# A change to a kernel

A Trainium2 kernel in raw Bass. Each change is traced through the code before it is run; then its result is given, and at the end why.

## The inputs

From the reference program:

~~~python
kernel_name = 'mk_rec_standalone_d1_rec_r8_7b5d07'
_drawn_inputs = setup_inputs
def setup_inputs(seed: int=0):
    np.random.seed(seed)
    _w = jnp.asarray
    def _rec_inputs():
        import jax
        import jax.numpy as jnp
        _rk = jax.random.key(seed)
        r_padded_embeddings = -0.000161372 + 0.999968 * jax.random.normal(jax.random.fold_in(_rk, 1), (512, 200, 128), jnp.float32)
        r_lengths = jax.random.randint(jax.random.fold_in(_rk, 2), (512,), 1, 200, jnp.int32)
        return (r_padded_embeddings, r_lengths)
    r_padded_embeddings, r_lengths = _rec_inputs()
    def _L0_rec_setup():
        import jax, jax.numpy as jnp
        import numpy as np
        LN_EPS = 1e-05
        key = jax.random.key(seed)
        k1, k2, k3 = jax.random.split(key, 3)
        B, L, D = (512, 200, 128)
        padded_embeddings = jax.random.normal(k1, (B, L, D), dtype=jnp.float32)
        lengths = jnp.maximum(jax.random.randint(k2, (B,), 0, L), 1).astype(jnp.int64)
        w_att = jax.random.normal(k3, (D,), dtype=jnp.float32) * (1.0 / np.sqrt(D))
        b_att = jnp.zeros((1,), dtype=jnp.float32)
        ln_gamma = jnp.ones((D,), dtype=jnp.float32)
        ln_beta = jnp.zeros((D,), dtype=jnp.float32)
        return {'padded_embeddings': padded_embeddings, 'lengths': lengths, 'w_att': w_att, 'b_att': b_att, 'ln_gamma': ln_gamma, 'ln_beta': ln_beta}
    _L0_rec_all = _L0_rec_setup()
    _L0_rec_in = {k: v for k, v in _L0_rec_all.items() if k in ('w_att', 'b_att', 'ln_gamma', 'ln_beta')}
    del _L0_rec_all
    return {'r_padded_embeddings': r_padded_embeddings, 'r_lengths': r_lengths, 'L0_rec_w_att': _L0_rec_in['w_att'], 'L0_rec_b_att': _L0_rec_in['b_att'], 'L0_rec_ln_gamma': _L0_rec_in['ln_gamma'], 'L0_rec_ln_beta': _L0_rec_in['ln_beta']}
def setup_inputs(seed=0):
    import zlib
    import numpy as np
    out = dict(_drawn_inputs(seed))
    spreads = {'L0_rec_ln_gamma': (1.0, 0.2), 'L0_rec_ln_beta': (0.0, 0.1)}
    factors = {}
    for name, (base, spread) in spreads.items():
        noise = np.random.default_rng([zlib.crc32(name.encode()), seed]).standard_normal(out[name].shape)
        drawn = base * np.exp(spread * noise) if base else spread * noise
        out[name] = jnp.asarray(drawn.astype(out[name].dtype))
    for name, factor in factors.items():
        out[name] = (out[name] * factor).astype(out[name].dtype)
    return out
~~~

## The kernel

This version passes the check below. Lines that stand in the diff are not repeated here, as marked.

~~~python
from contextlib import ExitStack
import concourse.bass as bass
from concourse import mybir
ALU = mybir.AluOpType
ACT = mybir.ActivationFunctionType
AX_X = mybir.AxisListType.X
F32 = mybir.dt.float32
I32 = mybir.dt.int32
P = 128
LN_EPS = 1e-5
MASKED = -3.0e38
def attention_pool_layernorm(nc, x, lengths, w_att, b_att, ln_gamma, ln_beta, out):
    B, L, D = x.shape
    SEGS = 8
    ROWS = L // SEGS
    TB = P // SEGS
    TILES = B // TB
    PB = 2 * TB
    GROUPS = P // PB
    SLOTS = 2 * GROUPS
    ROUNDS = TILES // SLOTS
    BUFS = 4
    QUAD = 32
    LAST, LAST_ROUND = TILES - 1, ROUNDS - 1
    LAST_PAIR = TILES // 2 - 1
# ... lines 26 to 44 stand in the diff
    len_tiles = lengths.rearrange("(t b) -> t b", b=TB)
    with ExitStack() as ctx:
        def sb(name, shape, dt=F32):
            return ctx.enter_context(nc.sbuf_tensor(name, shape, dt))
        def psum(name, shape):
            return ctx.enter_context(nc.psum_tensor(name, shape, F32))
# ... lines 51 to 60 stand in the diff
        len_i = sb("len_i", [TILES, TB], I32)
        len_f = sb("len_f", [TILES, TB])
# ... lines 63 to 73 stand in the diff
        seg_max = sb("seg_max", [P, 2, QUAD])
        turned = sb("turned", [P, 2, QUAD])
        neg_batch_max = sb("neg_batch_max", [P, 2, QUAD // SEGS])
        neg_max = sb("neg_max", [P, 2, QUAD])
        probs = sb("probs", [P, BUFS, ROWS])
        seg_sum = sb("seg_sum", [P, BUFS])
        weights = sb("weights", [P, BUFS, ROWS, PB])
        partial = sb("partial", [P, 2, D])
        raw = sb("raw", [P, ROUNDS, D])
        stats = sb("stats", [P, 6])
        mean_var = sb("mean_var", [P, 2])
        var = sb("var", [P, ROUNDS])
        eps_z2 = sb("eps_z2", [P, ROUNDS])
        std = sb("std", [P, ROUNDS])
# ... lines 88 to 103 stand in the diff
        setup_step = sem("setup_step")
# ... lines 105 to 112 stand in the diff
        masked_ready = sem("masked_ready")
        seg_max_ready = sem("seg_max_ready")
        turned_ready = sem("turned_ready")
        batch_max_ready = sem("batch_max_ready")
        neg_max_ready = sem("neg_max_ready")
        probs_ready = sem("probs_ready")
        weights_ready = sem("weights_ready")
        end_weights_ready = sem("end_weights_ready")
        tiles_summed = sem("tiles_summed")
        partial_copied = sem("partial_copied")
        raw_summed = sem("raw_summed")
        z_summed = sem("z_summed")
        raw_copied = sem("raw_copied")
        stats_ready = sem("stats_ready")
        mean_var_ready = sem("mean_var_ready")
        eps_z2_ready = sem("eps_z2_ready")
        std_ready = sem("std_ready")
        rstd_ready = sem("rstd_ready")
        var_ready = sem("var_ready")
        scaled_ready = sem("scaled_ready")
        result_ready = sem("result_ready")
# ... lines 134 to 155 stand in the diff
            sp.dma_start(out_rounds[:, LAST_ROUND, :], result[:, LAST_ROUND, :]).then_inc(out_written, 16)
            sp.wait_ge(out_written, 2 * 16)
        @block.gpsimd
        def _(pool):
            pool.memset(ident[:, :], 1.0).then_inc(select_step, 1)
            pool.memset(sel[:, :], 1.0).then_inc(select_step, 1)
            pool.wait_ge(select_step, 2)
            pool.affine_select(out=ident[:, :], in_=ident[:, :], compare_op=ALU.is_equal, fill=0.0, base=0,
                               pattern=[[-1, P]], channel_multiplier=1).then_inc(consts_made, 1)
            pool.affine_select(out=sel[:, :], in_=sel[:, :], compare_op=ALU.is_ge, fill=0.0, base=SEGS * TB,
                               pattern=[[-SEGS, 3 * TB]], channel_multiplier=1).then_inc(select_step, 1)
            pool.wait_ge(select_step, 3)
            pool.affine_select(out=sel[:, :], in_=sel[:, :], compare_op=ALU.is_ge, fill=0.0,
                               base=SEGS - 1 - SEGS * TB,
                               pattern=[[SEGS, 3 * TB]], channel_multiplier=-1).then_inc(consts_made, 1)
            pool.iota(pos[:, :], pattern=[[1, ROWS]], base=0, channel_multiplier=ROWS,
                      allow_small_or_imprecise_dtypes=True).then_inc(consts_made, 1)
            pool.iota(len_off[:, :], pattern=[[L, TB]], base=0, channel_multiplier=0,
                      allow_small_or_imprecise_dtypes=True).then_inc(consts_made, 1)
            pool.memset(seg_max[:, :, :], 0.0).then_inc(zeros_written, 1)
            for b in range(BUFS):
                other = (1 - b % 2) * TB
# ... lines 178 to 257 stand in the diff
                    act.wait_ge(mean_var_ready, ROUNDS)
                    variance = mean_var[:, 1:2]
                else:
                    act.wait_ge(var_ready, g + 1)
                    variance = var[:, g:g + 1]
                act.activation(std[:, g:g + 1], variance, ACT.Sqrt,
                               bias=eps_z2[:, g:g + 1]).then_inc(std_ready, 1)
# ... lines 265 to 317 stand in the diff
                dve.wait_ge(len_landed, 16)
                dve.tensor_copy(len_f[:, :], len_i[:, :]).then_inc(setup_step, 1)
                dve.wait_ge(setup_step, 2)
                dve.tensor_tensor(len_end[:, :], len_f[:, :], len_off[:, :], ALU.add).then_inc(setup_step, 1)
                dve.wait_ge(setup_step, 3)
                dve.tensor_copy(len_exp[:, :, :],
# ... lines 324 to 374 stand in the diff
                              ).then_inc(neg_max_ready, 1)
            CHAIN = (mask, segment_max, turn, across_segments, turn_back)
            def read_raw(g):
# ... lines 378 to 388 stand in the diff
                dve.reciprocal(rstd[:, lo:hi], std[:, lo:hi]).then_inc(rstd_ready, 1)
# ... lines 390 to 432 stand in the diff
            dve.tensor_tensor(
                weights[:, b, DVE_SPREAD:ROWS, half * TB:(half + 1) * TB],
# ... lines 435 to 449 stand in the diff
def kernel(**inputs):
    import numpy as _np
    import concourse.bacc as _bacc
    from concourse import mybir as _mybir
    from concourse.bass_utils import run_bass_kernel_spmd as _run
    nc = _bacc.Bacc("TRN2", target_bir_lowering=False, num_devices=1)
    arrays, args = {}, []
    for name in _INS:
        a = _np.ascontiguousarray(inputs[name])
        arrays[f"in_{name}_dram"] = a
        args.append(nc.dram_tensor(f"in_{name}_dram", a.shape, _mybir.dt.from_np(a.dtype), kind="ExternalInput").ap())
    B, _, D = inputs['r_padded_embeddings'].shape
    args.append(nc.dram_tensor("out_dram", (B, D), _mybir.dt.float32, kind="ExternalOutput").ap())
    attention_pool_layernorm(nc, *args)
    r = _run(nc, [arrays], core_ids=[0])
    return r.results[0]["out_dram"]
~~~

## The check

Each version is built for the chip and then run in the instruction-level simulator with its race detector on. The run must end, and the outputs must be finite and agree with the reference within bounds. A version can fail by a data race, a semaphore race, a deadlock, NaN or inf, wrong values, a read of memory that it has not written, or a refusal by the build. The simulator fills memory that was never written with NaN and refuses most reads of bytes that still belong to an earlier tile.

## Change 1, to the kernel above

~~~diff
--- before.py
+++ after.py
@@ -26,19 +26,33 @@
     FIRST_LOADS = ((0, 8), (8, 17), (17, ROWS))
     LOADS = ((0, ROWS),)
     LAST_LOADS = ((0, 8), (8, 17), (17, 22), (22, ROWS))
-    POOL_PARTS = (((3, 8), (8, 12)), ((3, 8), (8, 12)))
-    LAST_PARTS = ((3, 8), (8, 12))
+    POOL_PARTS = ((3, 8), (8, 12))
     POOL_FIRST, POOL_ROWS = 3, 9
     DVE_SPREAD = 9
-    def loads_of(t):
-        return FIRST_LOADS if t == 0 else LAST_LOADS if t == LAST else LOADS
-    def pool_parts(t):
-        return LAST_PARTS if t == LAST else POOL_PARTS[t % 2]
-    def load_with(t, j):
-        return [k for k, (lo, hi) in enumerate(loads_of(t)) if lo <= j < hi][0]
-    def dve_rows(t):
-        (lo, _), (_, hi) = pool_parts(t)[0], pool_parts(t)[-1]
-        return [j for j in range(ROWS) if not lo <= j < hi]
+    HEAD = 6
+    def tile(g, i):
+        return SLOTS * g + i
+    def pair_of(g, i):
+        return GROUPS * g + i // 2
+    def since(g, i, n):
+        return not isinstance(g, int) or tile(g, i) >= n
+    def is_first(g, i):
+        return isinstance(g, int) and tile(g, i) == 0
+    def is_last(g, i):
+        return isinstance(g, int) and tile(g, i) == LAST
+    def loads_of(g, i):
+        return FIRST_LOADS if is_first(g, i) else LAST_LOADS if is_last(g, i) else LOADS
+    def load_with(g, i, j):
+        return [k for k, (lo, hi) in enumerate(loads_of(g, i)) if lo <= j < hi][0]
+    DVE_ROWS = [j for j in range(ROWS) if not POOL_PARTS[0][0] <= j < POOL_PARTS[-1][1]]
+    def each_tile(eng, step):
+        for t in range(HEAD):
+            step(0, t)
+        with eng.Fori(0, LAST_ROUND) as g:
+            for i in range(HEAD, HEAD + SLOTS):
+                step(g, i)
+        for i in range(HEAD, SLOTS):
+            step(LAST_ROUND, i)
     assert L % SEGS == 0 and D == P and PB == 32 and TILES % SLOTS == 0 and SLOTS % BUFS == 0
     x_tiles = x.rearrange("(t b) (s j) d -> t (b s) (j d)", b=TB, s=SEGS)
     out_rounds = out.rearrange("(g p) d -> p g d", p=P)
@@ -51,10 +65,11 @@
         def sem(name):
             return ctx.enter_context(nc.semaphore(name))
         xs = [sb(f"x_slot{s}", [P, ROWS, D]) for s in range(SLOTS)]
+        ones = sb("ones", [1, P])
+        rows_in = sb("rows_in", [1, 3 * D + 1])
         w_rep = sb("w_rep", [P, D])
-        gamma_rep = sb("gamma_rep", [P, D])
-        beta_rep = sb("beta_rep", [P, D])
-        b_rep = sb("b_rep", [P, 1])
+        rest_rep = sb("rest_rep", [P, 2 * D + 1])
+        gamma_rep, beta_rep, b_rep = rest_rep[:, 0:D], rest_rep[:, D:2 * D], rest_rep[:, 2 * D:2 * D + 1]
         ident = sb("ident", [P, P])
         sel = sb("sel", [P, 3 * TB])
         fold = sb("fold", [P, PB])
@@ -63,11 +78,9 @@
         len_off = sb("len_off", [TILES, TB])
         len_end = sb("len_end", [TILES, TB])
         len_exp = sb("len_exp", [TILES, TB, SEGS])
-        len_p = sb("len_p", [P, TILES])
         pos = sb("pos", [P, ROWS])
         is_pad = sb("is_pad", [P, TILES, ROWS])
-        penalty = sb("penalty", [P, TILES, ROWS])
-        dve_prods = sb("dve_prods", [P, 2, ROWS, D])
+        dve_prods = sb("dve_prods", [P, 2, ROWS - POOL_ROWS, D])
         pool_prods = sb("pool_prods", [P, 2, POOL_ROWS, D])
         scores = sb("scores", [P, BUFS, ROWS])
         masked = sb("masked", [P, BUFS, ROWS])
@@ -88,16 +101,17 @@
         rstd = sb("rstd", [P, ROUNDS])
         scaled = sb("scaled", [P, ROUNDS, D])
         result = sb("result", [P, ROUNDS, D])
-        w_ps = psum("w_ps", [P, 512])
-        len_ps = psum("len_ps", [P, 512])
+        vec_ps = psum("vec_ps", [P, 512])
+        w_ps, gamma_ps = vec_ps[:, 0:D], vec_ps[:, D:2 * D]
+        penalty = psum("penalty", [P, 2 * 512])[:, :].rearrange("p (t j) -> p t j", t=TILES)[:, :, 0:ROWS]
         partial_ps = [psum(f"partial_ps{k}", [P, 512]) for k in range(2)]
         raw_ps = psum("raw_ps", [P, 512])
         z_ps = psum("z_ps", [P, 512])
+        len_ps = raw_ps[:, 0:TILES]
         w_landed = sem("w_landed")
         len_landed = sem("len_landed")
-        b_landed = sem("b_landed")
-        gamma_landed = sem("gamma_landed")
-        beta_landed = sem("beta_landed")
+        rest_landed = sem("rest_landed")
+        ones_made = sem("ones_made")
         select_step = sem("select_step")
         consts_made = sem("consts_made")
         zeros_written = sem("zeros_written")
@@ -105,8 +119,12 @@
         len_exp_ready = sem("len_exp_ready")
         len_p_ready = sem("len_p_ready")
         w_ps_ready = sem("w_ps_ready")
-        x_landed = [[sem(f"x_landed{s}_{k}") for k in range(max(len(loads_of(t)) for t in range(s, TILES, SLOTS)))]
-                    for s in range(SLOTS)]
+        w_rep_ready = sem("w_rep_ready")
+        rest_ps_ready = sem("rest_ps_ready")
+        rest_rep_ready = sem("rest_rep_ready")
+        x_landed = [sem(f"x_landed{s}") for s in range(SLOTS)]
+        x_first_landed = [sem(f"x_first_landed{k}") for k in range(1, len(FIRST_LOADS))]
+        x_end_landed = [sem(f"x_end_landed{k}") for k in range(1, len(LAST_LOADS))]
         dve_scores = sem("dve_scores")
         prods_ready = sem("prods_ready")
         act_scores = sem("act_scores")
@@ -134,22 +152,31 @@
         out_written = sem("out_written")
         def row_vector(v):
             return v.rearrange("(o d) -> o d", o=1)
-        def landed(t, k):
-            return x_landed[t % SLOTS][k]
-        def landings(t, k):
-            return 16 * sum(k < len(loads_of(u)) for u in range(t % SLOTS, t + 1, SLOTS))
-        def chain_of(t):
-            return t // 2 if t < LAST - 1 else LAST_PAIR + t - (LAST - 1)
+        def wait_landed(eng, g, i, k):
+            if k == 0:
+                eng.wait_ge(x_landed[i % SLOTS], 16 * (g + i // SLOTS + 1))
+            else:
+                eng.wait_ge((x_first_landed if is_first(g, i) else x_end_landed)[k - 1], 16)
+        def of_round(buf, g):
+            return buf[:, bass.ds(g, 1), :].rearrange("p o d -> p (o d)")
         block = ctx.enter_context(nc.Block())
         @block.sync
         def _(sp):
-            for t in range(TILES):
-                s = t % SLOTS
-                if t >= SLOTS:
-                    sp.wait_ge(tiles_summed, t - SLOTS + 1)
-                for k, (lo, hi) in enumerate(loads_of(t)):
+            def load(g, i):
+                s = i % SLOTS
+                for k, (lo, hi) in enumerate(loads_of(g, i)):
+                    landed = x_landed[s] if k == 0 else (x_first_landed if is_first(g, i) else x_end_landed)[k - 1]
                     sp.dma_start(xs[s][:, lo:hi, :].rearrange("p j d -> p (j d)"),
-                                 x_tiles[t, :, lo * D:hi * D]).then_inc(landed(t, k), 16)
+                                 x_tiles[tile(g, i), :, lo * D:hi * D]).then_inc(landed, 16)
+            for i in range(SLOTS):
+                load(0, i)
+            with sp.Fori(1, LAST_ROUND) as g:
+                for i in range(SLOTS):
+                    sp.wait_ge(tiles_summed, tile(g, i) - SLOTS + 1)
+                    load(g, i)
+            for i in range(SLOTS):
+                sp.wait_ge(tiles_summed, tile(LAST_ROUND, i) - SLOTS + 1)
+                load(LAST_ROUND, i)
             sp.wait_ge(result_ready, LAST_ROUND)
             sp.dma_start(out_rounds[:, 0:LAST_ROUND, :], result[:, 0:LAST_ROUND, :]).then_inc(out_written, 16)
             sp.wait_ge(result_ready, ROUNDS)
@@ -178,80 +205,87 @@
                 pool.memset(weights[:, b, :, other:other + TB], 0.0).then_inc(zeros_written, 1)
             pool.wait_ge(consts_made, 4)
             pool.wait_ge(zeros_written, 1 + BUFS)
-            pool.wait_ge(w_landed, 16)
-            def multiply(t):
-                if t >= 2:
-                    pool.wait_ge(act_scores, t - 1)
-                for lo, hi in pool_parts(t):
-                    k = load_with(t, lo)
-                    assert k == load_with(t, hi - 1)
-                    pool.wait_ge(landed(t, k), landings(t, k))
-                    pool.tensor_tensor(pool_prods[:, t % 2, lo - POOL_FIRST:hi - POOL_FIRST, :],
-                                       xs[t % SLOTS][:, lo:hi, :],
+            pool.wait_ge(w_rep_ready, 1)
+            def multiply(g, i):
+                if since(g, i, 2):
+                    pool.wait_ge(act_scores, tile(g, i) - 1)
+                waited = -1
+                for lo, hi in POOL_PARTS:
+                    k = load_with(g, i, hi - 1)
+                    if k > waited:
+                        wait_landed(pool, g, i, k)
+                        waited = k
+                    pool.tensor_tensor(pool_prods[:, i % 2, lo - POOL_FIRST:hi - POOL_FIRST, :],
+                                       xs[i % SLOTS][:, lo:hi, :],
                                        w_rep[:, :].unsqueeze(1).to_broadcast([P, hi - lo, D]),
                                        ALU.mult).then_inc(prods_ready, 1)
-            def spread(t, lo=0, hi=ROWS):
-                b, half = t % BUFS, t % 2
-                pool.wait_ge(probs_ready, t + 1)
-                if t >= BUFS:
-                    pool.wait_ge(tiles_summed, t - BUFS + 1)
+            def spread(g, i, lo=0, hi=ROWS):
+                b, half = i % BUFS, i % 2
+                pool.wait_ge(probs_ready, tile(g, i) + 1)
+                if since(g, i, BUFS):
+                    pool.wait_ge(tiles_summed, tile(g, i) - BUFS + 1)
                 pool.tensor_tensor(
                     weights[:, b, lo:hi, half * TB:(half + 1) * TB],
                     probs[:, b, lo:hi].unsqueeze(2).to_broadcast([P, hi - lo, TB]),
                     sel[:, TB:2 * TB].unsqueeze(1).to_broadcast([P, hi - lo, TB]),
                     ALU.mult).then_inc(weights_ready, 1)
-            for t in range(TILES):
-                multiply(t)
-                if t >= 2:
-                    spread(t - 2)
-            spread(LAST - 1)
-            spread(LAST, lo=0, hi=DVE_SPREAD)
+            def step(g, i):
+                multiply(g, i)
+                if since(g, i, 2):
+                    spread(g, i - 2)
+            each_tile(pool, step)
+            spread(LAST_ROUND, SLOTS - 2)
+            spread(LAST_ROUND, SLOTS - 1, lo=0, hi=DVE_SPREAD)
         @block.scalar
         def _(act):
-            act.dma_start(w_rep[:, :], row_vector(w_att).broadcast_to([P, D])).then_inc(w_landed, 16)
+            act.dma_start(rows_in[:, 0:D], row_vector(w_att)).then_inc(w_landed, 16)
             act.dma_start(len_i[:, :], len_tiles).then_inc(len_landed, 16)
-            act.dma_start(b_rep[:, :], row_vector(b_att).broadcast_to([P, 1])).then_inc(b_landed, 16)
-            act.wait_ge(w_landed, 16)
-            act.copy(w_ps[:, 0:D], w_rep[:, :]).then_inc(w_ps_ready, 1)
-            act.dma_start(gamma_rep[:, :], row_vector(ln_gamma).broadcast_to([P, D])).then_inc(gamma_landed, 16)
-            act.dma_start(beta_rep[:, :], row_vector(ln_beta).broadcast_to([P, D])).then_inc(beta_landed, 16)
-            def sum_row(t, j):
-                prods = pool_prods[:, t % 2, j - POOL_FIRST, :]
-                done = act.activation(prods, prods, ACT.Copy, accum_out=scores[:, t % BUFS, j:j + 1])
-                if j == pool_parts(t)[-1][1] - 1:
+            act.dma_start(rows_in[:, D:2 * D], row_vector(ln_gamma)).then_inc(rest_landed, 16)
+            act.dma_start(rows_in[:, 2 * D:3 * D], row_vector(ln_beta)).then_inc(rest_landed, 16)
+            act.dma_start(rows_in[:, 3 * D:3 * D + 1], row_vector(b_att)).then_inc(rest_landed, 16)
+            act.wait_ge(w_ps_ready, 1)
+            act.copy(w_rep[:, :], z_ps[:, 0:D]).then_inc(w_rep_ready, 1)
+            act.wait_ge(rest_ps_ready, 1)
+            act.copy(rest_rep[:, :], z_ps[:, D:3 * D + 1]).then_inc(rest_rep_ready, 1)
+            def sum_row(g, i, j):
+                prods = pool_prods[:, i % 2, j - POOL_FIRST, :]
+                done = act.activation(prods, prods, ACT.Copy, accum_out=scores[:, i % BUFS, j:j + 1])
+                if j == POOL_PARTS[-1][1] - 1:
                     done.then_inc(act_scores, 1)
-            def exponentials(t):
-                b, c = t % BUFS, chain_of(t)
-                if t >= BUFS:
-                    act.wait_ge(z_summed, (t - BUFS) // 2 + 1)
-                act.wait_ge(neg_max_ready, c + 1)
-                act.activation(probs[:, b, :], masked[:, b, :], ACT.Exp, bias=neg_max[:, t // 2 % 2, t % 2:t % 2 + 1],
+            def exponentials(g, i, chain):
+                b = i % BUFS
+                if since(g, i, BUFS):
+                    act.wait_ge(z_summed, pair_of(g, i) - 1)
+                act.wait_ge(neg_max_ready, chain + 1)
+                act.activation(probs[:, b, :], masked[:, b, :], ACT.Exp, bias=neg_max[:, i // 2 % 2, i % 2:i % 2 + 1],
                                accum_out=seg_sum[:, b:b + 1]).then_inc(probs_ready, 1)
-            def copy_partial(pair):
-                act.wait_ge(tiles_summed, 2 * pair + 2)
-                act.copy(partial[:, pair % 2, :], partial_ps[pair % 2][:, 0:D]).then_inc(partial_copied, 1)
+            def copy_partial(g, i):
+                half = i // 2 % 2
+                act.wait_ge(tiles_summed, tile(g, i) + 2)
+                act.copy(partial[:, half, :], partial_ps[half][:, 0:D]).then_inc(partial_copied, 1)
             def square_z(g):
                 act.wait_ge(z_summed, GROUPS * (g + 1))
-                act.activation(eps_z2[:, g:g + 1], z_ps[:, 0:1], ACT.Square,
+                act.activation(eps_z2[:, bass.ds(g, 1)], z_ps[:, 0:1], ACT.Square,
                                scale=LN_EPS ** 0.5).then_inc(eps_z2_ready, 1)
-            for t in range(TILES):
-                if t >= BUFS:
-                    act.wait_ge(masked_ready, chain_of(t - BUFS) + 1)
-                for n, (lo, hi) in enumerate(pool_parts(t)):
-                    act.wait_ge(prods_ready, 2 * t + n + 1)
+            def step(g, i):
+                if since(g, i, BUFS):
+                    act.wait_ge(masked_ready, pair_of(g, i) - 1)
+                for n, (lo, hi) in enumerate(POOL_PARTS):
+                    act.wait_ge(prods_ready, 2 * tile(g, i) + n + 1)
                     for j in range(lo, hi):
-                        sum_row(t, j)
-                    if n == 0 and t == LAST:
-                        exponentials(t - 1)
-                    elif n == 0 and t >= 2 and t % 2 == 0:
-                        exponentials(t - 2)
-                        exponentials(t - 1)
-                if t >= 4 and t % 2 == 0:
-                    copy_partial((t - 4) // 2)
-                if t >= SLOTS and t % SLOTS == 3:
-                    square_z(t // SLOTS - 1)
-            copy_partial(LAST_PAIR - 1)
-            exponentials(LAST)
+                        sum_row(g, i, j)
+                    if n == 0 and is_last(g, i):
+                        exponentials(g, i - 1, LAST_PAIR)
+                    elif n == 0 and since(g, i, 2) and i % 2 == 0:
+                        exponentials(g, i - 2, pair_of(g, i) - 1)
+                        exponentials(g, i - 1, pair_of(g, i) - 1)
+                if since(g, i, 4) and i % 2 == 0:
+                    copy_partial(g, i - 4)
+                if since(g, i, SLOTS) and i % SLOTS == 3:
+                    square_z(g + i // SLOTS - 1)
+            each_tile(act, step)
+            copy_partial(LAST_ROUND, SLOTS - 4)
+            exponentials(LAST_ROUND, SLOTS - 1, LAST_PAIR + 1)
             def deviation(g):
                 act.wait_ge(eps_z2_ready, g + 1)
                 if g == LAST_ROUND:
@@ -265,53 +299,63 @@
             for g in range(LAST_ROUND):
                 deviation(g)
             square_z(LAST_ROUND)
-            copy_partial(LAST_PAIR)
+            copy_partial(LAST_ROUND, SLOTS - 2)
             deviation(LAST_ROUND)
         @block.tensor
         def _(pe):
+            pe.wait_ge(ones_made, 1)
+            pe.wait_ge(w_landed, 16)
+            pe.matmul(z_ps[:, 0:D], ones[:, :], rows_in[:, 0:D], start=True, stop=True)
+            pe.matmul(w_ps, ones[:, :], rows_in[:, 0:D], start=True, stop=True).then_inc(w_ps_ready, 1)
+            pe.wait_ge(rest_landed, 3 * 16)
+            pe.wait_ge(w_rep_ready, 1)
+            pe.matmul(z_ps[:, D:3 * D + 1], ones[:, :], rows_in[:, D:3 * D + 1],
+                      start=True, stop=True).then_inc(rest_ps_ready, 1)
             pe.wait_ge(consts_made, 4)
             pe.wait_ge(len_exp_ready, 1)
-            pe.matmul(len_ps[:, 0:TILES], len_exp[:, :, :].rearrange("t b s -> t (b s)"),
+            pe.matmul(len_ps, len_exp[:, :, :].rearrange("t b s -> t (b s)"),
                       ident[0:TILES, 0:TILES], start=True, stop=True).then_inc(len_p_ready, 1)
-            def weighted_sums(t):
-                half, b, pair = t % 2, t % BUFS, t // 2
-                if half == 0 and pair >= 2:
-                    pe.wait_ge(partial_copied, pair - 1)
-                pe.wait_ge(weights_ready, t + 1)
+            def weighted_sums(g, i):
+                half, b = i % 2, i % BUFS
+                into = partial_ps[i // 2 % 2]
+                if half == 0 and since(g, i, BUFS):
+                    pe.wait_ge(partial_copied, pair_of(g, i) - 1)
+                pe.wait_ge(weights_ready, tile(g, i) + 1)
                 for j in range(ROWS):
-                    if t == LAST and j == DVE_SPREAD:
+                    if is_last(g, i) and j == DVE_SPREAD:
                         pe.wait_ge(end_weights_ready, 1)
                     m = half * ROWS + j
                     q = m % GROUPS
-                    done = pe.matmul(partial_ps[pair % 2][PB * q:PB * (q + 1), 0:D], weights[:, b, j, :],
-                                     xs[t % SLOTS][:, j, :],
+                    done = pe.matmul(into[PB * q:PB * (q + 1), 0:D], weights[:, b, j, :],
+                                     xs[i % SLOTS][:, j, :],
                                      start=(m < GROUPS), stop=(m >= 2 * ROWS - GROUPS))
                 done.then_inc(tiles_summed, 1)
-            def sum_z(pair):
-                q, b = pair % GROUPS, 2 * pair % BUFS
+            def sum_z(g, i):
+                q, b = i // 2 % GROUPS, i % BUFS
                 rows = slice(PB * q, PB * (q + 1))
-                if q == 0 and pair:
-                    pe.wait_ge(eps_z2_ready, pair // GROUPS)
-                pe.wait_ge(probs_ready, 2 * pair + 2)
+                if q == 0 and since(g, i, SLOTS):
+                    pe.wait_ge(eps_z2_ready, g + i // SLOTS)
+                pe.wait_ge(probs_ready, tile(g, i) + 2)
                 pe.matmul(z_ps[rows, 0:1], sel[:, TB:3 * TB], seg_sum[:, b:b + 1], start=True, stop=False)
                 pe.matmul(z_ps[rows, 0:1], sel[:, 0:2 * TB], seg_sum[:, b + 1:b + 2],
                           start=False, stop=True).then_inc(z_summed, 1)
-            def fold_groups(pair):
-                q = pair % GROUPS
-                if q == 0 and pair:
-                    pe.wait_ge(raw_copied, pair // GROUPS)
-                pe.wait_ge(partial_copied, pair + 1)
-                pe.matmul(raw_ps[PB * q:PB * (q + 1), 0:D], fold[:, :], partial[:, pair % 2, :],
+            def fold_groups(g, i):
+                q = i // 2 % GROUPS
+                if q == 0 and since(g, i, SLOTS):
+                    pe.wait_ge(raw_copied, g + i // SLOTS)
+                pe.wait_ge(partial_copied, pair_of(g, i) + 1)
+                pe.matmul(raw_ps[PB * q:PB * (q + 1), 0:D], fold[:, :], partial[:, i // 2 % 2, :],
                           start=True, stop=True).then_inc(raw_summed, 1)
-            for t in range(TILES):
-                if t == LAST:
-                    sum_z(LAST_PAIR)
-                weighted_sums(t)
-                if t % 2 == 1 and t < LAST:
-                    sum_z(t // 2)
-                if t % 2 == 0 and t:
-                    fold_groups(t // 2 - 1)
-            fold_groups(LAST_PAIR)
+            def step(g, i):
+                if is_last(g, i):
+                    sum_z(g, i - 1)
+                weighted_sums(g, i)
+                if i % 2 == 1 and not is_last(g, i):
+                    sum_z(g, i - 1)
+                if i % 2 == 0 and since(g, i, 2):
+                    fold_groups(g, i - 2)
+            each_tile(pe, step)
+            fold_groups(LAST_ROUND, SLOTS - 2)
         @block.vector
         def _(dve):
             def expand_lengths():
@@ -324,51 +368,49 @@
                                 len_end[:, :].unsqueeze(2).to_broadcast([TILES, TB, SEGS])).then_inc(len_exp_ready, 1)
             def make_penalty():
                 dve.wait_ge(len_p_ready, 1)
-                dve.tensor_copy(len_p[:, :], len_ps[:, 0:TILES]).then_inc(setup_step, 1)
+                dve.tensor_tensor(is_pad[:, :, :], pos[:, :].unsqueeze(1).to_broadcast([P, TILES, ROWS]),
+                                  len_ps.unsqueeze(2).to_broadcast([P, TILES, ROWS]),
+                                  ALU.is_ge).then_inc(setup_step, 1)
                 dve.wait_ge(setup_step, 4)
-                dve.tensor_tensor(is_pad[:, :, :], pos[:, :].unsqueeze(1).to_broadcast([P, TILES, ROWS]),
-                                  len_p[:, :].unsqueeze(2).to_broadcast([P, TILES, ROWS]),
-                                  ALU.is_ge).then_inc(setup_step, 1)
-                dve.wait_ge(setup_step, 5)
-                dve.wait_ge(b_landed, 16)
-                dve.tensor_scalar(penalty[:, :, :], is_pad[:, :, :], MASKED, b_rep[:, 0:1],
+                dve.wait_ge(rest_rep_ready, 1)
+                dve.tensor_copy(gamma_ps, gamma_rep).then_inc(setup_step, 1)
+                dve.tensor_scalar(penalty, is_pad[:, :, :], MASKED, b_rep,
                                   ALU.mult, ALU.add).then_inc(setup_step, 1)
                 dve.wait_ge(setup_step, 6)
-            def score_rows(t, lo, hi):
-                rows = dve_rows(t)
-                waited = {load_with(t, j) for j in rows[:lo]}
-                for i, j in list(enumerate(rows))[lo:hi]:
-                    k = load_with(t, j)
-                    if k not in waited:
-                        dve.wait_ge(landed(t, k), landings(t, k))
-                        waited.add(k)
-                    done = dve.tensor_tensor_reduce(dve_prods[:, t % 2, i, :], xs[t % SLOTS][:, j, :],
-                                                    w_ps[:, 0:D], 1.0, 0.0, ALU.mult, ALU.add,
-                                                    scores[:, t % BUFS, j:j + 1])
-                    if j == rows[-1]:
+            def score_rows(g, i, lo, hi):
+                waited = max([load_with(g, i, j) for j in DVE_ROWS[:lo]], default=-1)
+                for n, j in list(enumerate(DVE_ROWS))[lo:hi]:
+                    k = load_with(g, i, j)
+                    if k > waited:
+                        wait_landed(dve, g, i, k)
+                        waited = k
+                    done = dve.tensor_tensor_reduce(dve_prods[:, i % 2, n, :], xs[i % SLOTS][:, j, :],
+                                                    w_ps, 1.0, 0.0, ALU.mult, ALU.add,
+                                                    scores[:, i % BUFS, j:j + 1])
+                    if j == DVE_ROWS[-1]:
                         done.then_inc(dve_scores, 1)
-            def mask(c, t, n):
-                b = t % BUFS
-                dve.wait_ge(dve_scores, t + n)
-                dve.wait_ge(act_scores, t + n)
-                dve.tensor_tensor(masked[:, b:b + n, :], scores[:, b:b + n, :], penalty[:, t:t + n, :],
+            def mask(c, g, i, n):
+                b = i % BUFS
+                dve.wait_ge(dve_scores, tile(g, i) + n)
+                dve.wait_ge(act_scores, tile(g, i) + n)
+                dve.tensor_tensor(masked[:, b:b + n, :], scores[:, b:b + n, :], penalty[:, bass.ds(tile(g, i), n), :],
                                   ALU.add).then_inc(masked_ready, 1)
-            def segment_max(c, t, n):
-                b, h, v = t % BUFS, t % 2, t // 2 % 2
+            def segment_max(c, g, i, n):
+                b, h, v = i % BUFS, i % 2, i // 2 % 2
                 dve.wait_ge(masked_ready, c + 1)
                 dve.tensor_reduce(seg_max[:, v, h:h + n], masked[:, b:b + n, :], AX_X,
                                   ALU.max).then_inc(seg_max_ready, 1)
-            def turn(c, t, n):
-                v = t // 2 % 2
+            def turn(c, g, i, n):
+                v = i // 2 % 2
                 dve.wait_ge(seg_max_ready, c + 1)
                 dve.transpose(turned[:, v, :], seg_max[:, v, :]).then_inc(turned_ready, 1)
-            def across_segments(c, t, n):
-                v = t // 2 % 2
+            def across_segments(c, g, i, n):
+                v = i // 2 % 2
                 dve.wait_ge(turned_ready, c + 1)
                 dve.tensor_reduce(neg_batch_max[:, v, :], turned[:, v, :].rearrange("p (b s) -> p b s", s=SEGS),
                                   AX_X, ALU.max, negate=True).then_inc(batch_max_ready, 1)
-            def turn_back(c, t, n):
-                v = t // 2 % 2
+            def turn_back(c, g, i, n):
+                v = i // 2 % 2
                 dve.wait_ge(batch_max_ready, c + 1)
                 dve.transpose(neg_max[:, v, :].rearrange("p (b s) -> p b s", s=SEGS),
                               neg_batch_max[:, v, :].unsqueeze(2).to_broadcast([P, QUAD // SEGS, SEGS])
@@ -378,11 +420,10 @@
                 dve.wait_ge(raw_summed, GROUPS * (g + 1))
                 dve.bn_stats(stats[:, :], raw_ps[:, 0:D]).then_inc(stats_ready, 1)
             def moments(g):
-                dve.wait_ge(stats_ready, g + 1)
                 dve.bn_aggr(mean_var[:, :], stats[:, :]).then_inc(mean_var_ready, 1)
-            def centre(g, r):
+            def centre(g, r, gamma):
                 dve.wait_ge(mean_var_ready, g + 1)
-                dve.scalar_tensor_tensor(scaled[:, g, :], r, mean_var[:, 0:1], gamma_rep[:, :],
+                dve.scalar_tensor_tensor(of_round(scaled, g), r, mean_var[:, 0:1], gamma,
                                          ALU.subtract, ALU.mult).then_inc(scaled_ready, 1)
             def reciprocals(lo, hi):
                 dve.wait_ge(std_ready, hi)
@@ -390,43 +431,46 @@
             def normalise(g):
                 dve.wait_ge(rstd_ready, 1 if g < LAST_ROUND else 2)
                 dve.wait_ge(scaled_ready, g + 1)
-                dve.scalar_tensor_tensor(result[:, g, :], scaled[:, g, :], rstd[:, g:g + 1], beta_rep[:, :],
+                dve.scalar_tensor_tensor(result[:, g, :], scaled[:, g, :], rstd[:, g:g + 1], beta_rep,
                                          ALU.mult, ALU.add).then_inc(result_ready, 1)
+            dve.memset(ones[:, :], 1.0).then_inc(ones_made, 1)
             dve.wait_ge(consts_made, 4)
             dve.tensor_reduce(fold[:, :], ident[:, :].rearrange("p (q c) -> p c q", q=GROUPS), AX_X,
                               ALU.add).then_inc(setup_step, 1)
             dve.wait_ge(w_ps_ready, 1)
-            score_rows(0, 0, ROWS)
-            expand_lengths()
-            score_rows(1, 0, ROWS)
-            make_penalty()
-            dve.wait_ge(zeros_written, 1)
             CHAIN_AT = 5
-            for t in range(2, TILES):
+            def step(g, i):
                 links = ()
-                if t == LAST:
-                    links, first, n = CHAIN, t - 1, 1
-                elif t % 2 == 0:
-                    links, first, n = CHAIN, t - 2, 2
-                score_rows(t, 0, CHAIN_AT)
-                for i, link in enumerate(links):
-                    link(chain_of(first), first, n)
-                    score_rows(t, CHAIN_AT + i, CHAIN_AT + i + 1)
-                g, s = t // SLOTS - 1, t % SLOTS
-                score_rows(t, CHAIN_AT + len(links), ROWS - 2)
-                if g >= 0 and s == 4:
-                    read_raw(g)
-                    dve.tensor_copy(raw[:, g, :], raw_ps[:, 0:D]).then_inc(raw_copied, 1)
-                if g >= 0 and s == 5:
-                    moments(g)
-                if g >= 0 and s == 6:
-                    dve.wait_ge(mean_var_ready, g + 1)
-                    dve.tensor_copy(var[:, g:g + 1], mean_var[:, 1:2]).then_inc(var_ready, 1)
-                    dve.wait_ge(raw_copied, g + 1)
-                    dve.wait_ge(gamma_landed, 16)
-                    centre(g, raw[:, g, :])
+                if is_last(g, i):
+                    links, c, first, n = CHAIN, LAST_PAIR, i - 1, 1
+                elif i % 2 == 0 and since(g, i, 2):
+                    links, c, first, n = CHAIN, pair_of(g, i) - 1, i - 2, 2
+                score_rows(g, i, 0, CHAIN_AT)
+                for m, link in enumerate(links):
+                    link(c, g, first, n)
+                    score_rows(g, i, CHAIN_AT + m, CHAIN_AT + m + 1)
+                done, s = g + i // SLOTS - 1, i % SLOTS
+                score_rows(g, i, CHAIN_AT + len(links), len(DVE_ROWS) - 1)
+                if since(g, i, SLOTS) and s == 5:
+                    dve.wait_ge(stats_ready, done + 1)
+                score_rows(g, i, len(DVE_ROWS) - 1, len(DVE_ROWS))
+                if since(g, i, SLOTS) and s == 4:
+                    read_raw(done)
+                    dve.tensor_copy(of_round(raw, done), raw_ps[:, 0:D]).then_inc(raw_copied, 1)
+                if since(g, i, SLOTS) and s == 5:
+                    moments(done)
+                    dve.wait_ge(mean_var_ready, done + 1)
+                    dve.tensor_copy(var[:, bass.ds(done, 1)], mean_var[:, 1:2]).then_inc(var_ready, 1)
+                    dve.wait_ge(raw_copied, done + 1)
+                    centre(done, of_round(raw, done), gamma_ps)
+                if isinstance(g, int) and tile(g, i) == 0:
+                    expand_lengths()
+                if isinstance(g, int) and tile(g, i) == 1:
+                    make_penalty()
+                    dve.wait_ge(zeros_written, 1)
+            each_tile(dve, step)
             for link in CHAIN:
-                link(chain_of(LAST), LAST, 1)
+                link(LAST_PAIR + 1, LAST_ROUND, SLOTS - 1, 1)
             dve.wait_ge(probs_ready, TILES)
             dve.wait_ge(tiles_summed, LAST - BUFS + 1)
             b, half = LAST % BUFS, LAST % 2
@@ -435,15 +479,15 @@
                 probs[:, b, DVE_SPREAD:ROWS].unsqueeze(2).to_broadcast([P, ROWS - DVE_SPREAD, TB]),
                 sel[:, TB:2 * TB].unsqueeze(1).to_broadcast([P, ROWS - DVE_SPREAD, TB]),
                 ALU.mult).then_inc(end_weights_ready, 1)
-            dve.wait_ge(beta_landed, 16)
             reciprocals(0, LAST_ROUND)
             for g in range(LAST_ROUND):
                 normalise(g)
             g = LAST_ROUND
             read_raw(g)
+            dve.wait_ge(stats_ready, ROUNDS)
             moments(g)
             dve.wait_ge(scaled_ready, LAST_ROUND)
-            centre(g, raw_ps[:, 0:D])
+            centre(g, raw_ps[:, 0:D], gamma_rep)
             reciprocals(g, ROUNDS)
             normalise(g)
 _INS = ['r_padded_embeddings', 'r_lengths', 'L0_rec_w_att', 'L0_rec_b_att', 'L0_rec_ln_gamma', 'L0_rec_ln_beta']
~~~

### Trace

1. Hunks in order.
 - Tile indexing becomes `(g, i)` with `tile = 8g+i`. `each_tile` runs a head of 6, a register loop and a tail. `POOL_PARTS` is unified.
 - SBUF: `ones`, `rows_in` and `rest_rep` are new. `len_p` and the SBUF `penalty` go. `dve_prods` shrinks to 16 rows.
 - PSUM: `vec_ps` holds `w_ps` and `gamma_ps`. `penalty` takes two banks. `len_ps` aliases `raw_ps`.
 - Semaphores: `rest_landed`, `ones_made`, `w_rep_ready`, `rest_ps_ready`, `rest_rep_ready`, and split landing semaphores.
 - SP, Pool, ACT, PE and DVE bodies are rewritten in loop form. Vectors are replicated by K=1 matmuls, and the centring moves to s==5.

2. Constants: ROWS=25, TB=16, TILES=32, GROUPS=4, SLOTS=8, ROUNDS=4, LAST=31. The head gives tiles 0..5. The loop g=0,1,2 over i=6..13 gives 6..13, 14..21, 22..29. The tail at g=3, i=6,7 gives 30, 31. Every tile occurs once, taking the upper bound as exclusive.

3. Does `since(g, i, SLOTS)`, always true in the loop, misfire on tiles 6 and 7 at g=0? Its uses need s==3, 4 or 5, or q==0. In the loop these occur only at i=11, 12, 13 and at argument i=8, so tiles 6 and 7 never enter them. `since(..., BUFS)` inside `spread` and `exponentials` sees arguments of at least 4, where it is genuinely true.

4. SP: slot 0..7 loads for g=0, then g=1,2 in the loop, then g=3. The wait is `tile(g, i) - SLOTS + 1`: tile 8 waits 1, tile 16 waits 9, tile 31 waits 24, as before. `wait_landed` with k==0 asks 16*(g+i//8+1): tile 0 gives 16, tile 13 (g=0, i=13) gives 32 on slot 5, tile 31 gives 64. Each slot semaphore receives one 16 per round, because the extra pieces of tiles 0 and 31 go to their own semaphores. A reload cannot add early, since `tiles_summed` follows the scoring that waited.

5. Does `k > waited` skip a piece? For tile 0 the Pool parts give k=0 and k=1. DVE rows 0,1,2,12..24 give 0,1,2; tile 31 gives 0,1,2,3. Each piece read is waited for, and `DVE_ROWS[:lo]` restores the earlier maximum. There are 16 such rows, so n=0..15 fits `dve_prods`.

6. Pool: tile 2 waits `act_scores` 1 and tile 31 waits 30, the old t-1. `spread` of tile 4 waits `tiles_summed` 1, tile 29 waits 26. The tail spreads 30 and 31.

7. ACT: the `masked_ready` wait is pair-1. Tile 4 gives 1, tile 12 gives 5, tile 31 gives 14, which equals `chain_of(t-4)+1`. `exponentials` waits `z_summed` pair-1, equal to (t-4)//2+1. Tile 30 uses chain 15 and tile 31 chain 16. `copy_partial(g, i-4)` waits tile+2. At tile 30 it copies pair 13, and the tail copies pairs 14 and 15. `square_z` at i=11 takes rounds 0, 1, 2, for tiles 11, 19, 27.

8. PE: `weighted_sums` waits `partial_copied` pair-1: tile 4 waits 1, tile 30 waits 14. `sum_z(g, i-1)` at argument i=8 waits `eps_z2_ready` g+1. `fold_groups` at argument i=8 waits `raw_copied` g+1. Both match pair//4. The final `sum_z(3, 6)` uses q=3, b=2, and the final fold is pair 15.

9. Vector replication: `rows_in` holds w 0:128, gamma 128:256, beta 256:384, b 384. The matmul output `z_ps[:, 128:385]` stays under 512 columns. `rest_rep` gets gamma 0:128, beta 128:256 and b at 256, matching its slices. `rest_landed` is waited at 48, the full total of three DMAs, so no partial count serves. `ones` is written by DVE before `ones_made`, and DVE issues that memset first.

10. Does `w_ps_ready`, attached to the second matmul, cover the first one's `z_ps` output? The Trainium skill, on TensorE, states that matmuls start and complete in program order, so it does. The second writes another bank, so ACT's read of `z_ps` does not meet it. The rest matmul waits `w_rep_ready`.

11. Can `sum_z` of pair 0 write `z_ps[:, 0:1]` while ACT copies columns 128:385? It waits `probs_ready` 2, which needs `neg_max_ready`. That needs DVE past `make_penalty`, which contains `dve.wait_ge(rest_rep_ready, 1)`. This is a real chain and not mere queue order.

12. `len_ps` is `raw_ps[:, 0:32]`. DVE reads it for `is_pad` and then waits `setup_step` 4. The first fold write waits `partial_copied` 1, reached through tiles summed, weights, probs and `neg_max`, all after that wait. The bank is free.

13. `setup_step`: fold 1, `len_f` 2, `len_end` 3, `is_pad` 4, gamma copy 5, penalty 6. The waits 2, 3, 4, 6 meet exactly these. `gamma_ps` shares a bank with `w_ps`, but PE's only write there precedes `w_ps_ready`; afterwards DVE alone uses it.

14. Operand legality: `is_pad` has SBUF `pos` and PSUM `len_ps`. `mask` has SBUF scores and PSUM penalty. Loop centring has SBUF raw and PSUM gamma, and the last centring has PSUM raw and SBUF gamma. The Trainium skill allows VectorE one PSUM tensor input, and each has one. PSUM writes are fp32. Banks: 1+2+2+1+1=7 of 8.

15. `penalty` has stride 32 per tile and 25 columns used, all written for t=0..31. An even pair never crosses column 512. `mask` starts at `tile(g, first)`: tile 6 reads 4:6, tile 29's step has no chain, tile 31 reads tile 30 alone with c=15, and the tail reads 31.

16. DVE round work: i=12 reads round g at tiles 12, 20, 28, with `raw_summed` 4(g+1). At that PE step fold pair 4g+3 comes from tile 8g+8, so no cycle arises. At i=13, `stats_ready` done+1 is waited before `bn_aggr`, then `mean_var_ready` before the `var` copy and centring, and `raw_copied` before raw is read. The final round has its own `stats_ready` wait at 4. The removed gamma and beta waits are covered by `rest_rep_ready` and `setup_step` 6.

17. Start-up cycle? DVE makes `ones`, PE fills `z_ps` and `w_ps`, ACT copies `w_rep`, PE fills the rest, ACT copies it. DVE scores tile 0 and expands lengths, PE transposes them, and DVE makes the penalty after tile 1. ACT waits on products only after both copies. No back edge appears.

18. Weighing: all counts map onto the old ones. The remaining doubt is the builder's handling of register expressions in `wait_ge`, in `x_tiles[tile(g, i), ...]` and in `bass.ds` on the PSUM view, which the printed lines do not settle. The riskiest new access is the reuse of `z_ps` for replicated vectors, closed by `dve.wait_ge(rest_rep_ready, 1)`. The forecast is a pass.

Verdict before the run: it passes the check (chance of passing: 85 in 100).

### Result

The version passed the check. It also gave the right result on a Trainium2 chip.

## Why change 1 passed

A near version failed with a data race:

~~~text
PsumBankConflict: PSUM bank conflict (core 0): DVE READ(vec_ps) and the earlier Activation READ(vec_ps) both use PSUM bank 0, partitions 0-31, and nothing orders them: the earlier instruction is Activation instruction #6 and engine DVE is only synchronized with Activation instructions through #0.
Prior Instruction I-347 : ACT TensorCopy wait:S[w_ps_ready]>=1 out=[dt.float32@w_rep_set:[[128, 128], [1, 128]]] in=[dt.float32@vec_ps_set:[[512, 128], [1, 128]]]  update:S[w_rep_ready]++1
[cut]
~~~

From that version to this one (the hunks that bear on the fault; 5 others are left out):

~~~diff
--- before.py
+++ after.py
@@ -247,7 +245,7 @@
             act.dma_start(rows_in[:, 3 * D:3 * D + 1], row_vector(b_att)).then_inc(rest_landed, 16)
             act.wait_ge(w_ps_ready, 1)
-            act.copy(w_rep[:, :], w_ps).then_inc(w_rep_ready, 1)
+            act.copy(w_rep[:, :], z_ps[:, 0:D]).then_inc(w_rep_ready, 1)
             act.wait_ge(rest_ps_ready, 1)
-            act.copy(rest_rep[:, :], vec_ps[:, D:3 * D + 1]).then_inc(rest_rep_ready, 1)
+            act.copy(rest_rep[:, :], z_ps[:, D:3 * D + 1]).then_inc(rest_rep_ready, 1)
             def sum_row(g, i, j):
                 prods = pool_prods[:, i % 2, j - POOL_FIRST, :]
@@ -308,11 +306,13 @@
             pe.wait_ge(ones_made, 1)
             pe.wait_ge(w_landed, 16)
+            pe.matmul(z_ps[:, 0:D], ones[:, :], rows_in[:, 0:D], start=True, stop=True)
             pe.matmul(w_ps, ones[:, :], rows_in[:, 0:D], start=True, stop=True).then_inc(w_ps_ready, 1)
             pe.wait_ge(rest_landed, 3 * 16)
-            pe.matmul(vec_ps[:, D:3 * D + 1], ones[:, :], rows_in[:, D:3 * D + 1],
+            pe.wait_ge(w_rep_ready, 1)
+            pe.matmul(z_ps[:, D:3 * D + 1], ones[:, :], rows_in[:, D:3 * D + 1],
                       start=True, stop=True).then_inc(rest_ps_ready, 1)
             pe.wait_ge(consts_made, 4)
             pe.wait_ge(len_exp_ready, 1)
-            pe.matmul(len_ps[:, 0:TILES], len_exp[:, :, :].rearrange("t b s -> t (b s)"),
+            pe.matmul(len_ps, len_exp[:, :, :].rearrange("t b s -> t (b s)"),
                       ident[0:TILES, 0:TILES], start=True, stop=True).then_inc(len_p_ready, 1)
             def weighted_sums(g, i):
@@ -369,12 +369,11 @@
             def make_penalty():
                 dve.wait_ge(len_p_ready, 1)
-                dve.tensor_copy(len_p[:, :], len_ps[:, 0:TILES]).then_inc(setup_step, 1)
+                dve.tensor_tensor(is_pad[:, :, :], pos[:, :].unsqueeze(1).to_broadcast([P, TILES, ROWS]),
+                                  len_ps.unsqueeze(2).to_broadcast([P, TILES, ROWS]),
+                                  ALU.is_ge).then_inc(setup_step, 1)
                 dve.wait_ge(setup_step, 4)
-                dve.tensor_tensor(is_pad[:, :, :], pos[:, :].unsqueeze(1).to_broadcast([P, TILES, ROWS]),
-                                  len_ps[:, 0:TILES].unsqueeze(2).to_broadcast([P, TILES, ROWS]),
-                                  ALU.is_ge).then_inc(setup_step, 1)
-                dve.wait_ge(setup_step, 5)
                 dve.wait_ge(rest_rep_ready, 1)
-                dve.tensor_scalar(penalty[:, :, :], is_pad[:, :, :], MASKED, b_rep,
+                dve.tensor_copy(gamma_ps, gamma_rep).then_inc(setup_step, 1)
+                dve.tensor_scalar(penalty, is_pad[:, :, :], MASKED, b_rep,
                                   ALU.mult, ALU.add).then_inc(setup_step, 1)
                 dve.wait_ge(setup_step, 6)
~~~

The place most exposed is bank 0, `vec_ps`, just after `w_ps_ready`. Both ACT and DVE start on that semaphore: ACT copies out `w_rep`, and DVE's `score_rows` reads `w_ps`. The rule, in both the message and the PSUM skill page, is that two engines may not use one bank and quadrant unordered, reads against reads included.

Here PE computes the w product twice, and `act.copy(w_rep[:, :], z_ps[:, 0:D])` keeps ACT off bank 0. PE's next write to `z_ps` follows `pe.wait_ge(w_rep_ready, 1)`. Gamma enters bank 0 through DVE's own `dve.tensor_copy(gamma_ps, gamma_rep)`, so after `w_ps_ready` only DVE uses that bank.

The near version had `act.copy(w_rep[:, :], w_ps)`. The message names exactly that copy (I-347, output `w_rep_set`, input `vec_ps_set`) against a DVE read of `vec_ps`, likely the first `score_rows`. Its later PE write and ACT read of `vec_ps[:, D:3 * D + 1]` were also unordered with scoring; no message is shown for those. The near version's effect on a chip was not run; the skill page reports an error and wrong reads for such pairs.

The trace in hindsight. The forecast was right. Step 13 decided it: PE's only write to the `w_ps` bank precedes `w_ps_ready`, and "afterwards DVE alone uses it". Steps 10 and 11 close the matching risk in `z_ps`, with the `w_rep_ready` wait and the `rest_rep_ready` chain. Step 2 took the exclusive upper bound of the loop as given, and step 18 left open the register expressions in `wait_ge`, `x_tiles` and `bass.ds`; the pass settles these for the builder and simulator, and the right chip result agrees.

To carry over. When a value in PSUM is handed to two engines by one semaphore, check that no two engines touch that bank and quadrant unordered, even if both only read. A second copy in another bank separates them, provided that bank's later writer waits for the reader.
